# A change to a kernel

A Trainium2 kernel in raw Bass. Each change is traced through the code before it is run; then its result is given, and at the end why.

## The inputs

From the reference program:

~~~python
kernel_name = 'mk_gnn_resnorm_d2_gnn_r8_f88b37'
~~~

The reference program's inputs, by name, type and shape:

~~~text
x: float32 [6250, 256]
src: int32 [100000]
dst: int32 [100000]
edge_type_500: int32 [100000]
L0_gnn_relation_emb: float32 [500, 256]
L0_gnn_msg_w: float32 [4, 64, 64]
L0_gnn_msg_b: float32 [4, 64]
L0_gnn_upd_w: float32 [4, 64, 64]
L0_gnn_upd_b: float32 [4, 64]
L0_gnn_gate_w: float32 [1, 256]
L0_gnn_gate_b: float32 [1]
L1_gnn_W1l: float32 [256, 256]
L1_gnn_b1l: float32 [256]
L1_gnn_W1r: float32 [256, 256]
L1_gnn_W2l: float32 [256, 256]
L1_gnn_b2l: float32 [256]
L1_gnn_W2r: float32 [256, 256]
~~~

## The kernel

This version passes the check below. Parts that the changes do not touch are left out, as marked.

~~~python
from contextlib import ExitStack
import concourse.bass as bass
from concourse import mybir
F32 = mybir.dt.float32
F32R = mybir.dt.float32r
BF16 = mybir.dt.bfloat16
F16 = mybir.dt.float16
I32 = mybir.dt.int32
ALU = mybir.AluOpType
ACT = mybir.ActivationFunctionType
AX_X = mybir.AxisListType.X
P = 128
WINDOW = 48
# ... lines 14 to 39 left out
def gnn_program(nc, x, src, dst, typ, rel, msg_w, msg_b, upd_w, upd_b, gate_w, gate_b,
                W1l, b1l, W1r, W2l, b2l, W2r, out):
    N, D = x.shape
# ... lines 43 to 45 left out
    DH = D // P
# ... lines 47 to 53 left out
    NG = ceil_div(NCH, GC)
    EB = ceil_div(NG * GC, P)
# ... lines 56 to 58 left out
    WD = max(1, round(DENSE * NG / (SG * DW)))
# ... lines 60 to 69 left out
    AGGW = NB * P + max(WINDOW, WIDE, SGW)
# ... lines 71 to 87 left out
    with ExitStack() as ctx:
# ... lines 89 to 92 left out
        bank = [ctx.enter_context(nc.psum_tensor(f"bank{i}", [P, 512], F32)) for i in range(8)]
# ... lines 94 to 96 left out
        agg = arena[:, 0:DH * AGGW].rearrange("p (h n) -> p h n", h=DH)
# ... lines 98 to 112 left out
        def lent_rows(name, rows=P, widths=pass0_w):
            at = sum(w for n, w in list(widths.items())[:list(widths).index(name)])
            return rows_arena[0:rows, at:at + widths[name]]
        type_idx = sb("type_idx", [P, EB * P], I32)
# ... lines 117 to 147 left out
        def lent(name, rows=P):
            at = sum(w for n, w in list(arena_w.items())[:list(arena_w).index(name)])
            return arena[0:rows, at:at + arena_w[name]]
# ... lines 151 to 252 left out
        with nc.Block() as block:
# ... lines 254 to 277 left out
            def _(act):
# ... lines 279 to 288 left out
                for a in (1, 2):
                    act.wait_ge(s_edges[a], 16 * n_edge_dmas)
                    act.copy(rawf[:, a, :], raw[:, a, :]).then_inc(s_rawf[a], 1)
                for a in (1, 2):
                    act.wait_ge(s_edgeT[a], EB)
                    for b in range(0, EB, 4):
                        n = min(4, EB - b) * P
                        last = act.copy((dst_f if a == 1 else type_idx)[:, b * P:b * P + n],
                                        bank[2 * a + b // 4][:, 0:n])
                    last.then_inc(s_dst_cp if a == 1 else s_type_cp, 1)
                for i, n in enumerate(w_order):
                    act.wait_ge(s_wT, i + 1)
                    ps = turned_bank[:, :]
                    for ih in range(DH):
                        o = wT[n][:, ih, :]
                        v = ps[:, ih * D:(ih + 1) * D]
# ... lines 305 to 307 left out
                        last = act.copy(o, v)
# ... lines 309 to 314 left out
            def _(pool):
                done = [0]
                def step(ins):
                    done[0] += 1
                    ins.then_inc(s_pool, 1)
                    pool.wait_ge(s_pool, done[0])
# ... lines 321 to 372 left out
                step(pool.memset(agg, 0.0))
            @block.vector
            def _(dve):
                done = [0]
                def step(ins):
                    done[0] += 1
                    ins.then_inc(s_v, 1)
                    dve.wait_ge(s_v, done[0])
# ... lines 381 to 398 left out
                def window_base():
# ... lines 400 to 404 left out
                    step(dve.tensor_scalar(least[:, 1, :], least[:, 0, :], SLOPE, -float(SLACK), ALU.mult, ALU.add))
                    step(dve.tensor_scalar(least[:, 2, :], least[:, 1, :], 2.0 * SLACK, None, ALU.add))
                    step(dve.tensor_tensor(least[:, 0, :], base0[0:1, :], least[:, 1, :], ALU.is_lt))
                    step(dve.tensor_tensor(least[:, 1, :], base0[0:1, :], least[:, 2, :], ALU.is_gt))
                    step(dve.tensor_tensor(least[:, 0, :], least[:, 0, :], least[:, 1, :], ALU.add))
                    step(dve.tensor_reduce(small[0:1, 3:4], least[:, 0, :], AX_X, ALU.add))
# ... lines 411 to 425 left out
                    step(dve.tensor_reduce(small[:, 0:1], outside[:, :, :].rearrange("p a c -> p (a c)"), AX_X, ALU.add))
                    from_first = outside[:, 0, 0:NDP]
                    step(dve.tensor_tensor(from_first, dst_f[:, C0:C0 + NDP], chunk_first[:], ALU.subtract))
                    step(dve.scalar_tensor_tensor(out=src_dst_key[:], in0=idx_f[:, 1, :], scalar=float(CHUNK_W),
                                                  in1=from_first, op0=ALU.mult, op1=ALU.add))
# ... lines 431 to 437 left out
                    step(dve.tensor_reduce(small[:, 4:5], chunk_out[:, :, :].rearrange("p a c -> p (a c)"), AX_X, ALU.add))
                    step(dve.tensor_tensor(small[:, 0:1], small[:, 0:1], small[:, 4:5], ALU.add))
# ... lines 440 to 448 left out
                    step(dve.tensor_reduce(small[0:1, 5:6], chunk_row[:, :, :].rearrange("p a c -> p (a c)"), AX_X, ALU.add))
                    step(dve.tensor_tensor(small[0:1, 0:1], small[0:1, 0:1], small[0:1, 5:6], ALU.add))
                    dve.tensor_tensor(small[0:1, 0:1], small[0:1, 0:1], small[0:1, 3:4], ALU.add).then_inc(s_viol, 1)
                def window_rounds():
                    dve.wait_ge(s_violT, 1)
                    step(dve.tensor_scalar(small[:, 1:2], bank[6][:, 510:511], 1.0, None, ALU.min))
                    dve.tensor_scalar(rounds_int[:, :], small[0:1, 1:2], float(ROUNDS - 1), 1.0, ALU.mult, ALU.add)
                    dve.tensor_scalar(base_step[:, :], small[:, 1:2], float(WINDOW), None, ALU.mult)
                    step(dve.tensor_scalar(small[:, 2:3], small[:, 1:2], -1.0, 1.0, ALU.mult, ALU.add))
# ... lines 458 to 460 left out
                def logits():
                    dve.wait_ge(s_gate_in, 1)
                    step(dve.tensor_reduce(gate[:, 2, :], rel_rest[:, :, 0:D], AX_X, ALU.add))
                    dve.tensor_scalar(gate[:, 0, :], gate[:, 2, :], gate_bias[:, 0:1], None, ALU.add).then_inc(s_logit, 1)
                def gates():
                    dve.wait_ge(s_exp, 1)
                    step(dve.tensor_scalar(gate[:, 2, :], gate[:, 1, :], 1.0, None, ALU.add))
# ... lines 468 to 531 left out
                    if i == at_first:
                        pe.wait_ge(s_dst_cp, 1)
                        pe.wait_ge(s_wT_cp, 6)
                        pe.matmul(bank[6][:, 0:NG], ones[0:1, :], dst_f[0:1, 0:NG * GC:GC],
                                  start=True, stop=True)
                        pe.matmul(bank[0][:, 0:NDP], ones[0:1, :], dst_f[0:1, C0:C0 + NDP],
                                  start=True, stop=True).then_inc(s_first, 1)
                    if i == at_viol:
                        pe.wait_ge(s_viol, 2)
                        pe.wait_ge(s_first_cp, 1)
                        pe.matmul(bank[6][:, 510:511], ones[:, :], small[:, 0:1], start=True, stop=True).then_inc(s_violT, 1)
        setup.close()
# ... lines 544 to 551 stand in the diff
                    lent_rows("types_h", RP).bitcast(F16).rearrange("p (r e) -> p r e", r=2),
                    lent_rows("msg").rearrange("p (r c f) -> p r c f", r=2, c=GC))
        def fetch_weight(name, tile, fetched):
            with nc.Block() as block:
                @block.sync
                def _(sp):
                    sp.dma_start(tile[:, :, :], weights[name][:, :, :]).then_inc(fetched, 16)
                    sp.wait_ge(fetched, 16)
        def edge_pass(k):
            first = k == 0
            ring = RING0 if first else RING
            table = table0 if first else tables[k - 1]
            width = TW if first else D
            with ExitStack() as tmp, ExitStack() as rctx:
# ... lines 566 to 587 left out
                else:
# ... lines 589 to 591 left out
                    hT = sb(f"hT{k}", [P, 2, DH, P], F32, tmp)
                    s_h = [lsem(f"s_h{i}") for i in range(HB)]
                    s_hT = lsem("s_hT")
                    s_hT_cp = lsem("s_hTcp")
                    s_z = lsem("s_z")
                    s_z_add = lsem("s_zadd")
                    s_fetched = lsem("s_fetched")
                    pass_sems += s_h + [s_hT, s_hT_cp, s_z, s_z_add, s_fetched]
                    w_r = sb(f"w_r{k}", [P, DH, D], F32, tmp)
                    fetch_weight(Wr, w_r, s_fetched)
                    z_at = [[b for b in range(NB) if b * NG // NB == g] for g in range(NG)]
# ... lines 603 to 606 left out
                with nc.Fori(0, rounds) as _round:
                    with nc.Block() as block:
# ... lines 609 to 620 left out
                        def _(sp):
# ... lines 622 to 630 left out
                            else:
                                for b in range(NB):
                                    if b >= HB:
                                        sp.wait_ge(s_hT, b - HB + 1)
# ... lines 635 to 638 left out
                        def _(act):
                            if first:
                                for g in range(NG):
# ... lines 642 to 644 left out
                                    act.copy(types_h[:, g % 2, :], types_i[:, g % 3, :]).then_inc(s_types_h, 1)
                            else:
                                for b in range(NB):
                                    act.wait_ge(s_hT, b + 1)
                                    if b >= 2:
                                        act.wait_ge(s_z, b - 1)
                                    act.copy(hT[:, b % 2, :, :].rearrange("p h n -> p (h n)"),
                                             bank[6][:, 0:D]).then_inc(s_hT_cp, 1)
                        @block.vector
                        def _(dve):
# ... lines 655 to 692 left out
                            def add_window(g):
# ... lines 694 to 696 left out
                                at = dve.value_load(base_int[0:1, g:g + 1], min_val=0, max_val=N - 1)
                                ps = seg_bank[g % 2][:, 0:DH * WINDOW].rearrange("p (h w) -> p h w", h=DH)
                                if first:
                                    dst_row = seg_row[:, bass.ds(at, WINDOW)]
                                    dve.tensor_tensor(dst_row, dst_row,
                                                      seg_bank[g % 2][0:SETW, DH * WINDOW:(DH + 1) * WINDOW], ALU.add)
                                dst_cols = agg[:, :, bass.ds(at, WINDOW)]
                                dve.tensor_tensor(dst_cols, dst_cols, ps, ALU.add).then_inc(s_add, 1)
                            def z_add(b):
                                dve.wait_ge(s_z, b + 1)
                                dve.tensor_tensor(node_rows[:, b, :], bank[7][:, 0:D], bias[bl][:, :],
                                                  ALU.add).then_inc(s_z_add, 1)
# ... lines 709 to 718 left out
                            else:
                                window_hots(0)
                                zb = 0
                                for g in range(NG):
                                    if g + 1 < NG:
                                        window_hots(g + 1)
                                    for b in z_at[g]:
# ... lines 726 to 730 left out
                            dve.tensor_scalar(base_cur[:, :], base_cur[:, :], base_step[:, 0:1], None,
                                              ALU.add).then_inc(s_add, 1)
                            dve.wait_ge(s_add, NG + 1)
                        @block.tensor
                        def _(pe):
# ... lines 736 to 768 left out
                            def z_turn(b):
                                n = P if b < NFULL else NREM
                                pe.wait_ge(s_h[b % HB], 16 * (b // HB + 1))
                                if b >= 1:
                                    pe.wait_ge(s_hT_cp, b)
# ... lines 774 to 776 left out
                                last.then_inc(s_hT, 1)
                            def z_product(b):
                                pe.wait_ge(s_hT_cp, b + 1)
                                if b >= 1:
                                    pe.wait_ge(s_z_add, b)
                                for h in range(DH):
                                    last = pe.matmul(bank[7][:, 0:D], hT[:, b % 2, h, :], w_r[:, h, :],
                                                     start=(h == 0), stop=(h == DH - 1))
                                last.then_inc(s_z, 1)
# ... lines 786 to 791 left out
                            else:
                                for g in range(NG):
                                    for b in z_at[g]:
# ... lines 795 to 801 left out
        def node_stage(k):
            first, final = k == 0, k == 3
            Wl = ("msg", "W1l", "W2l", "W2l")[k]
            dest = out if final else tables[k]
            norm = first or final
            with ExitStack() as tmp:
# ... lines 808 to 824 left out
                s_vec, s_vT, s_vT_cp, s_o, s_y = (lsem(n) for n in ("s_vec", "s_vT", "s_vTcp", "s_o", "s_y"))
                s_c, s_var, s_std, s_ready = (lsem(n) for n in ("s_c", "s_var", "s_std", "s_ready"))
# ... lines 827 to 829 left out
                s_x1 = [lsem(f"s_x1{i}") for i in range(RB)] if final else []
                spans = [(b, min(BATCH, NB - b)) for b in range(0, NB, BATCH)]
                with nc.Block() as block:
                    @block.sync
                    def _(sp):
# ... lines 835 to 842 left out
                        if final:
                            for b in range(NB):
                                if b >= RB:
                                    sp.wait_ge(s_y, b - RB + 1)
# ... lines 847 to 850 left out
                    def _(act):
# ... lines 852 to 856 left out
                        def finish(i):
                            b0, n = spans[i]
                            if norm:
# ... lines 860 to 862 left out
                        for b in range(NB):
                            if first:
# ... lines 865 to 867 left out
                                act.copy(vT[:, b % 2, :], bank[2 + b % 2][:, 0:D]).then_inc(s_vT_cp, 1)
                            if not norm:
                                act.wait_ge(s_y, b + 1)
                                act.activation(node_rows[:, b, :], node_rows[:, b, :], ACT.Relu).then_inc(s_ready, 1)
# ... lines 872 to 874 left out
                    def _(pool):
                        total = 0
                        for i, (b0, n) in enumerate(spans):
                            if not final:
                                pool.wait_ge(s_a, b0 + n)
                                pool.memset(agg[:, :, b0 * P:(b0 + n) * P], 0.0).then_inc(s_clear, 1)
                            pool.wait_ge(s_ready, b0 + n)
                            total += rows_out(pool, dest, node_rows[:, b0:b0 + n], b0, n, s_store)
                        pool.wait_ge(s_store, 16 * total)
                        if not final:
                            pool.wait_ge(s_clear, len(spans))
                    @block.vector
                    def _(dve):
                        done = [0]
                        def step(ins):
                            track(ins)
                            dve.wait_ge(s_c, done[0])
# ... lines 892 to 906 left out
                        def take(b):
                            dve.wait_ge(s_a, b + 1)
                            ps = bank[b % 2][:, 0:D]
                            if first:
                                if b >= 2:
                                    dve.wait_ge(s_vT, b - 1)
                                step(dve.scalar_tensor_tensor(out=vec[:, b % 2, :], in0=bias["msg"][:, :],
                                                              scalar=s_sum[:, b:b + 1], in1=ps,
                                                              op0=ALU.mult, op1=ALU.add))
                                dve.scalar_tensor_tensor(out=vec[:, b % 2, :], in0=vec[:, b % 2, :],
                                                         scalar=ddst[:, b:b + 1], in1=node_rows[:, b, :],
                                                         op0=ALU.mult, op1=ALU.add).then_inc(s_vec, 1)
                            else:
                                ins = dve.scalar_tensor_tensor(out=node_rows[:, b, :], in0=ps,
                                                               scalar=rdeg[:, b:b + 1], in1=node_rows[:, b, :],
                                                               op0=ALU.mult, op1=ALU.add)
                                if final:
# ... lines 924 to 927 left out
                                    step(dve.tensor_tensor(node_rows[0:n, b, :], node_rows[0:n, b, :],
                                                           x1_in[0:n, b % RB, :], ALU.add))
                                    dve.sem_inc(s_y, 1)
                                    moments(b)
                                else:
                                    ins.then_inc(s_y, 1)
                        def give(b):
                            dve.wait_ge(s_o, b + 1)
                            ps = bank[4 + b % 2][:, 0:D]
                            step(dve.tensor_tensor(node_rows[:, b, :], ps, node_rows[:, b, :], ALU.add))
                            dve.sem_inc(s_y, 1)
                            step(dve.tensor_tensor(node_rows[:, b, :], node_rows[:, b, :], bias["upd"][:, :], ALU.add))
# ... lines 940 to 943 left out
                        def variance(i):
                            b0, n = spans[i]
                            dve.wait_ge(s_c, done[0])
                            step(dve.tensor_scalar(std[:, 0, b0:b0 + n], mv[:, b0:b0 + n, 1], LN_EPS, None, ALU.add))
                            dve.sem_inc(s_var, 1)
                        def normalise(i):
# ... lines 950 to 952 left out
                            for b in range(b0, b0 + n):
                                dve.tensor_scalar(node_rows[:, b, :], node_rows[:, b, :], mv[:, b, 0:1],
                                                  std[:, 2, b:b + 1], ALU.subtract, ALU.mult).then_inc(s_ready, 1)
# ... lines 956 to 969 left out
                        elif final:
# ... lines 971 to 983 left out
                    def _(pe):
# ... lines 985 to 989 left out
                        def product(b):
                            if b >= 2:
                                pe.wait_ge(s_vec if first else (s_a_free if final else s_y), b - 1)
                            for h in range(DH):
                                last = pe.matmul(bank[b % 2][:, 0:D], agg[:, h, b * P:(b + 1) * P], w_l[:, h, :],
# ... lines 995 to 1004 left out
                        def update(b):
                            pe.wait_ge(s_vT_cp, b + 1)
                            if b >= 2:
                                pe.wait_ge(s_y, b - 1)
# ... lines 1009 to 1024 left out
        def one_round_layer(k):
            first, final = k == 0, k == 3
            norm = first or final
            ring = RING0 if first else RING
            table = table0 if first else tables[k - 1]
            dest = out if final else tables[k]
            width = TW if first else D
            Wl = ("msg", "W1l", "W2l", "W2l")[k]
            WORK = WORK0 if first else WORK1
            groups = NG if first else G0
            units = 0 if first else WD * NB
            unit_slot = [3 + u * (groups - 3 - EARLY - (WD - 1)) // units + u // NB for u in range(units)]
            added_slot = [unit_slot[NB * (w + 1) - 1] + 1 for w in range(0 if first else WD)]
# ... lines 1038 to 1044 stand in the diff
            last_window, last_dense = [], []
            for b in range(NB):
                last_window.append(max([w for w in range(windows) if first_dst_at_least(GW * w) < P * (b + 1)
                                        and (first or dst_below(GW * w) > P * b)], default=-1))
                last_dense.append(max([w for w in range(len(added_slot)) if
                                       first_dst_at_least(G0 + SG * DW * w) < P * (b + 1)], default=-1))
            ready = [max(last_quad(last_window[b]) + TURN + 1 if last_window[b] >= 0 else 0, added_slot[last_dense[b]] + 1 if last_dense[b] >= 0 else 0) for b in range(NB)]
            order = sorted(range(NB), key=lambda b: (ready[b], b))
            start = []
            for j, b in enumerate(order):
                start.append(max([ready[b]] + ([start[j - 1] + (3 if first else 1)] if j else []) +
                                 ([start[j - WORK] + 10] if j >= WORK and norm else [])))
            slots = max(start[-1] + (7 if first else 8), groups + TURN)
            def at(slot, after):
                return [j for j in range(NB) if start[j] + after == slot]
            def z_at(slot):
                return [j for j in range(0 if first else NB) if max(0, start[j] - 2) == slot]
# ... lines 1062 to 1083 left out
            with ExitStack() as tmp:
# ... lines 1085 to 1098 left out
                s_c, s_a, s_take, s_y, s_var, s_std, s_ready = (
                    lsem(n) for n in ("s_c", "s_a", "s_take", "s_y", "s_var", "s_std", "s_ready"))
                s_work = [lsem(f"s_work{i}") for i in range(WORK)] if norm else []
# ... lines 1102 to 1121 left out
                    staged = sb("staged", [P, STAGES, NB, CHUNK_W], BF16, tmp)
                    s_count_hot, s_count, s_staged, s_counted, s_zeroed, s_type_last = (
                        lsem(n) for n in ("s_count_hot", "s_count", "s_staged", "s_counted", "s_zeroed", "s_type_last"))
                    s_count_out = [lsem(f"s_count_out{i}") for i in range(COUNT_BUFS)]
                    s_rdeg, s_ddst, s_vT, s_vT_cp, s_o = (
                        lsem(n) for n in ("s_rdeg", "s_ddst", "s_vT", "s_vTcp", "s_o"))
                else:
                    rows = lent_rows("rows", P, late_w).rearrange("p (r c f) -> p r c f", r=ring, c=GC)
                    row_pairs = sb(f"row_pairs{k}", [P, ROW_PAIRS, 2, GC, D], F32R, tmp)
                    hot = (rel_pairs_all[:, :, :, :].rearrange("p k a f -> p (k a f)")[:, 0:HOTS * GC * WIDE]
                           .rearrange("p (r c w) -> p r c w", r=HOTS, c=GC))
                    bl = "b1l" if k == 1 else "b2l"
# ... lines 1134 to 1140 stand in the diff
                    h_pairs = sb(f"h_pairs{k}", [P, HALVES, 2, HALF, D], F32R, tmp)
                    wide_counts = sb(f"wide_counts{k}", [P, HALVES, DW, HALF, SGW], F32R, tmp)
                    s_h = [lsem(f"s_h{i}") for i in range(ceil_div(NB, HTILE))]
                    s_tile = [lsem(f"s_tile{i}") for i in range(ATILES)]
                    s_hT, s_hT_cp, s_z = (lsem(n) for n in ("s_hT", "s_hTcp", "s_z"))
                    s_row_hi, s_row_lo = lsem("s_row_hi"), lsem("s_row_lo")
                    s_half_hi, s_half_lo, s_wide, s_tile_read, s_half_used, s_dense_added = (
                        lsem(n) for n in ("s_half_hi", "s_half_lo", "s_wide", "s_tile_read", "s_half_used", "s_dense_added"))
                seg_bank = [bank[4], bank[4]] if first else [bank[4], bank[5]]
                turned = bank[5][:, 0:3 * P] if first else bank[1][:, 0:2 * P]
                relation_bank = [bank[0], bank[1], bank[7]]
# ... lines 1152 to 1158 stand in the diff
                    return work[:, j % WORK, :]
                def tile_of(u):
                    return u // NB * TPW + u % NB // HTILE
                def batch_dmas(i):
                    return out_dmas(i * HTILE, min(HTILE, NB - i * HTILE))
                with nc.Block() as block:
                    @block.gpsimd
                    def _(pool):
                        for g in range(groups):
                            if g >= ring:
                                pool.wait_ge(s_free if first else s_row_lo, g - ring + 1)
                            for c in range(chunks_of(g)):
# ... lines 1171 to 1175 left out
                            for i, c in enumerate(pool_rel(g)):
                                col = g * GC + c
                                pool.indirect_dma_start(
                                    out=rel_rows[:, g % ring, i, :], out_offset=None, in_=table_rel[:, :],
                                    in_offset=bass.IndirectOffsetOnAxis(ap=type_idx[:, col:col + 1], axis=0),
                                ).then_inc(s_rows[g % ring], 16)
                    @block.sync
                    def _(sp):
# ... lines 1184 to 1199 left out
                        def store(j):
                            sp.wait_ge(s_ready, j + 1)
                            n, b = rows_of(j), order[j]
                            sp.dma_start(dest[b * P:b * P + n, :], node_tile(j)[0:n, :]).then_inc(s_store[j % WORK], 16)
# ... lines 1204 to 1227 left out
                        if not first:
                            sp.dma_start(w_l[:, :, :], weights[Wl][:, :, :]).then_inc(s_weights, 16)
                            sp.dma_start(w_r[:, :, :], weights[Wr][:, :, :]).then_inc(s_weights, 16)
# ... lines 1231 to 1233 left out
                        for s in range(slots):
# ... lines 1235 to 1239 left out
                                        store_counts(i // SGC)
                            else:
                                if s == 0:
                                    load_batch(0)
                                    for t in range(ATILES):
                                        load_tile(t)
                                    for i in range(1, len(s_h)):
                                        load_batch(i)
                                for t in range(ATILES, WD * TPW):
                                    if max(half_slot[v] for v in range(len(half_slot)) if tile_of_half(v) == t - ATILES) == s:
                                        load_tile(t)
                            if norm:
# ... lines 1252 to 1258 stand in the diff
                        for i in range(COUNT_BUFS if first else 0):
                            sp.wait_ge(s_count_out[i], 16 * len(range(i, 2 * WD * DW, COUNT_BUFS)))
                    @block.scalar
                    def _(act):
                        def type_offs(g):
                            lo, hi = made_edges(g)
                            n = hi - lo
                            if n:
                                act.wait_ge(s_types[g % TYPES], 16 * (g // TYPES + 1))
                                if g >= 1:
                                    act.wait_ge(s_type_hot, g)
                                n = (chunks_of(g) - len(pool_rel(g))) * P
# ... lines 1271 to 1276 left out
                        def type_hots(g):
                            lo, hi = made_edges(g)
                            n = (chunks_of(g) - len(pool_rel(g))) * P
                            if hi > lo:
                                if g >= 2:
                                    act.wait_ge(s_rel_mm, products(g - 1))
                                for kk in range(ACT_HOTS):
                                    last = act.activation(type_hot[:, g % 2, kk, 0:n], type_off[:, kk, 0:n], ACT.Relu,
                                                          bias=ones[0:RP, 0:1], scale=-1.0)
                                last.then_inc(s_type_hot, 1)
                        def row_highs(g):
# ... lines 1288 to 1290 left out
                            act.copy(row_pairs[:, g % ROW_PAIRS, 0, :, :], rows[:, g % ring, :, :]).then_inc(s_row_hi, 1)
                        def half_highs(v):
# ... lines 1293 to 1298 left out
                            act.copy(h_pairs[:, v % HALVES, 0, 0:n, :], h_res[:, b:b + n, :]).then_inc(s_half_hi, 1)
                            act.wait_ge(s_tile[t % ATILES], 16 * (t // ATILES + 1))
                            act.copy(wide_counts[:, v % HALVES, :, 0:n, :],
# ... lines 1302 to 1305 left out
                        def evacuate(slot):
                            for w in [w for w in range(windows) if last_quad(w) + (2 if first else 1) == slot]:
                                act.wait_ge(s_seg, last_quad(w) + 1)
                                if w >= 2:
                                    act.wait_ge(s_turned, w - 1)
                                act.copy(window_sum[:, w % 2, 0:sum_cols],
                                         seg_bank[w % 2][:, 0:sum_cols]).then_inc(s_evac, 1)
                        def stage_count(i):
# ... lines 1314 to 1316 left out
                            for h, (lo, hi) in enumerate(halves):
                                last = act.copy(staged[:, i % STAGES, lo:hi, :].rearrange("p b w -> p (b w)"),
# ... lines 1319 to 1327 left out
                        for s in range(slots):
                            if first:
                                evacuate(s)
                                for b in at(s, 4):
# ... lines 1332 to 1336 left out
                                for b in at(s, 1):
                                    act.wait_ge(s_rdeg, b + 1)
                                    act.activation(ddst[:, b:b + 1], rdeg[:, b:b + 1], ACT.Sqrt).then_inc(s_ddst, 1)
                                for i in counts_at(2 * s):
                                    stage_count(i)
                                for b in at(s, 2):
                                    act.wait_ge(s_vT, b + 1)
                                    if b >= 2:
                                        act.wait_ge(s_o, b - 1)
                                    act.copy(vT[:, b % 2, :], vec_bank).then_inc(s_vT_cp, 1)
                                if s + 2 < NG:
                                    type_hots(s + 2)
                            if not first:
                                if s == 0:
# ... lines 1351 to 1372 stand in the diff
                        def track(ins):
                            done[0] += 1
                            ins.then_inc(s_c, 1)
                        def step(ins):
                            track(ins)
                            dve.wait_ge(s_c, done[0])
                        if first:
                            dve.memset(types_i, 0)
                            step(dve.memset(msg, 0.0))
                            step(dve.memset(msg[:, :, :, D + 1], 1.0))
                            step(dve.memset(count[:], 0.0))
                            dve.memset(work[:], 0.0).then_inc(s_start, 1)
# ... lines 1385 to 1395 left out
                        def message(g, c):
# ... lines 1397 to 1402 left out
                            if c in pool_rel(g):
                                relation = rel_rows[:, g % ring, pool_rel(g).index(c), 0:D + 1]
# ... lines 1405 to 1423 left out
                        def add_window(w):
# ... lines 1425 to 1428 left out
                            if first:
                                dst_row = seg_row[0:2, bass.ds(at_col, WIDE)]
                                dve.tensor_tensor(dst_row, dst_row, turned[0:2, DH * P:(DH + 1) * P], ALU.add)
                            dst_cols = agg[:, :, bass.ds(at_col, WIDE)]
                            dve.tensor_tensor(dst_cols, dst_cols,
                                              turned[:, 0:DH * P].rearrange("p (h w) -> p h w", h=DH),
                                              ALU.add).then_inc(s_add, 1)
# ... lines 1436 to 1442 left out
                        def count_add(i):
# ... lines 1444 to 1458 left out
                            for h, (lo, hi) in enumerate(halves):
                                cols = count[:, (q + h) % COUNT_BUFS, 0:hi - lo, bass.ds(at_col, CHUNK_W)]
                                last = dve.tensor_tensor(cols, cols, staged[:, i % STAGES, lo:hi, :], ALU.add)
# ... lines 1462 to 1473 left out
                        def add_dense(w):
                            dve.wait_ge(s_half_used, (w + 1) * HPW)
                            if windows_now[0]:
                                dve.wait_ge(s_add, windows_now[0])
                            for q in range(DW):
                                g = G0 + SG * (DW * w + q)
                                at_col = dve.value_load(base_int[0:1, g:g + 1], min_val=0, max_val=N - 1)
                                for h in range(DH):
                                    cols = agg[:, h, bass.ds(at_col, SGW)]
                                    last = dve.tensor_tensor(cols, cols, bank[2 + h][:, q * SGW:(q + 1) * SGW], ALU.add)
                                    track(last)
                                dve.wait_ge(s_c, done[0])
                            dve.sem_inc(s_dense_added, 1)
                        def degrees(b):
                            dve.wait_ge(s_a, b + 1)
                            dve.tensor_copy(s_sum[:, b:b + 1], pick_bank[:, 0:1])
                            step(dve.tensor_scalar(degs[:, b:b + 1], pick_bank[:, 1:2], 1.0, None, ALU.max))
                            dve.reciprocal(rdeg[:, b:b + 1], degs[:, b:b + 1]).then_inc(s_rdeg, 1)
                        def clear(b):
# ... lines 1493 to 1499 stand in the diff
                                if b >= 2:
                                    dve.wait_ge(s_vT, b - 1)
                                step(dve.scalar_tensor_tensor(out=vec[:, b % 2, :], in0=bias["msg"][:, :],
                                                              scalar=s_sum[:, b:b + 1], in1=ps,
                                                              op0=ALU.mult, op1=ALU.add))
                                dve.scalar_tensor_tensor(out=vec[:, b % 2, :], in0=vec[:, b % 2, :],
                                                         scalar=ddst[:, b:b + 1], in1=node_tile(b),
                                                         op0=ALU.mult, op1=ALU.add).then_inc(s_take, 1)
                            else:
                                dve.wait_ge(s_z, b + 1)
                                other = bias[bl][:, :]
                                if final:
                                    dve.wait_ge(s_work[b % WORK], 16 * (b // WORK + 1))
                                    other = node_tile(b)
                                elif b >= WORK:
                                    dve.wait_ge(s_store[b % WORK], 16 * (b // WORK))
# ... lines 1516 to 1522 stand in the diff
                                dve.sem_inc(s_y, 1)
                            if not final:
                                clear(order[b])
                        def give(b):
                            dve.wait_ge(s_o, b + 1)
                            y = node_tile(b)
                            step(dve.tensor_tensor(y, vec_bank, y, ALU.add))
                            dve.sem_inc(s_y, 1)
                            step(dve.tensor_tensor(y, y, bias["upd"][:, :], ALU.add))
                        def moments(b):
                            step(dve.bn_stats(stats[:, b % 2, :], node_tile(b)))
                            step(dve.bn_aggr(mv[:, b, :], stats[:, b % 2, :]))
                            step(dve.tensor_scalar(mv[:, b, 1:2], mv[:, b, 1:2], LN_EPS, None, ALU.add))
                            dve.reciprocal(rstd[:, 0, b:b + 1], mv[:, b, 1:2]).then_inc(s_var, 1)
                        def normalise(b):
                            dve.wait_ge(s_std, b + 1)
                            dve.tensor_scalar(node_tile(b), node_tile(b), mv[:, b, 0:1], rstd[:, 1, b:b + 1],
                                              ALU.subtract, ALU.mult).then_inc(s_ready, 1)
# ... lines 1541 to 1550 left out
                        for s in range(slots):
                            if first:
                                if s < NG:
                                    message(s, 0)
                                for b in at(s, 1):
# ... lines 1556 to 1560 left out
                                for b in at(s, 3):
# ... lines 1562 to 1566 left out
                                for b in at(s, 1):
                                    take(b)
                                if s < NG:
                                    message(s, 3)
                                    window_hots(s)
                                if s + 2 < NG:
                                    type_last(s + 2)
                                for i in counts_at(2 * s - 1):
                                    count_add(i)
                                for i in counts_at(2 * s + 3):
                                    count_hots(i)
                                for w in turned_at(s):
                                    add_window(w)
# ... lines 1580 to 1589 stand in the diff
                                    half_lows(v)
                                for w in turned_at(s):
                                    add_window(w)
                            if not first:
                                for b in at(s, 1):
                                    take(b)
                                    if final:
                                        moments(b)
                            if norm:
                                for b in at(s, 4 if first else 6):
                                    normalise(b)
                        dve.wait_ge(s_c, done[0])
                    @block.tensor
                    def _(pe):
# ... lines 1604 to 1667 left out
                                pe.wait_ge(s_half_lo, v + 1)
                                pe.wait_ge(s_wide, v + 1)
                            if b == 0 and w:
                                pe.wait_ge(s_dense_added, w)
                            for h in range(DH):
                                for part in range(2):
                                    last = pe.matmul(bank[2 + h][:, 0:DW * SGW],
                                                     h_pairs[:, v % HALVES, part, b % HALF, h * P:(h + 1) * P],
                                                     wide_counts[:, v % HALVES, :, b % HALF, :],
                                                     start=(b == 0 and part == 0), stop=(b == NB - 1 and part == 1))
                            if b == NB - 1 or b % HALF == HALF - 1:
                                last.then_inc(s_half_used, 1)
                        def z_turn(j):
                            i = order[j] // HTILE
                            pe.wait_ge(s_h[i], 16 * batch_dmas(i))
# ... lines 1683 to 1697 stand in the diff
                            b = order[j]
                            if j == 0 and not first:
                                pe.wait_ge(s_weights, 32)
                            if last_window[b] >= 0:
                                pe.wait_ge(s_add, last_window[b] + 1)
                            if last_dense[b] >= 0:
                                pe.wait_ge(s_dense_added, last_dense[b] + 1)
                            if first:
                                if windows_turned:
                                    pe.wait_ge(s_add, windows_turned)
                                if j >= 1:
# ... lines 1709 to 1718 stand in the diff
                            pe.wait_ge(s_take, b + 1)
                            for h in range(DH):
                                last = pe.transpose(vec_bank[:, h * P:(h + 1) * P],
                                                    vec[:, b % 2, h * P:(h + 1) * P], ident[:])
                            last.then_inc(s_vT, 1)
                        def update(b):
                            pe.wait_ge(s_vT_cp, b + 1)
                            for h in range(DH):
                                last = pe.matmul(vec_bank, vT[:, b % 2, h * P:(h + 1) * P],
                                                 wT["upd"][:, h, :], start=(h == 0), stop=(h == DH - 1))
                            last.then_inc(s_o, 1)
                        windows_turned, picked = 0, 0
                        for s in range(slots):
                            if first:
# ... lines 1733 to 1741 left out
                                for b in at(s, 2):
# ... lines 1743 to 1749 left out
                                for b in at(s, 0):
                                    product(b, windows_turned)
                                    picked = b + 1
                                for b in at(s, 2):
                                    update(b)
                            else:
                                for j in z_at(s):
# ... lines 1757 to 1764 left out
                                for j in at(s, 0):
# ... lines 1766 to 1795 left out
~~~

## The check

Each version is built for the chip and then run in the instruction-level simulator with its race detector on. The run must end, and the outputs must be finite and agree with the reference within bounds. A version can fail by a data race, a semaphore race, a deadlock, NaN or inf, wrong values, a read of memory that it has not written, or a refusal by the build. The simulator fills memory that was never written with NaN and refuses most reads of bytes that still belong to an earlier tile.

## Change 1, to the kernel above

~~~diff
--- before.py
+++ after.py
@@ -544,8 +544,13 @@
         def end_of_stage(of_pool_dmas, sems):
             for s in of_pool_dmas:
                 nc.gpsimd.dma_reset(range(s.num, s.num + 1))
-            for s in sems:
-                nc.gpsimd.sem_clear(s)
+            numbers = sorted(s.num for s in sems)
+            firsts = [n for n in numbers if n - 1 not in numbers]
+            for n in firsts:
+                end = n
+                while end in numbers:
+                    end += 1
+                nc.gpsimd.sem_clear(range(n, end))
             nc.all_engine_barrier()
         def pass0_tiles():
             return (lent_rows("types_i", RP).bitcast(I32).rearrange("p (r e) -> p r e", r=3),
@@ -1038,7 +1043,8 @@
             windows = ceil_div(groups, GW)
             def last_quad(w):
                 return min(groups, GW * (w + 1)) - 1
-            TURN = 3 if first else 2
+            TURN = 3
+            HT = 3
             HOTS = MSGS if first else 4
             def turned_at(slot):
                 return [w for w in range(windows) if last_quad(w) + TURN == slot]
@@ -1134,7 +1140,7 @@
                     Wr = "W1r" if k == 1 else "W2r"
                     w_l, w_r = wT["msg"], wT["upd"]
                     s_weights = lsem("s_weights")
-                    hT = type_idx[:, 0:2 * D].bitcast(F32).rearrange("p (r f) -> p r f", r=2)
+                    hT = type_idx[:, 0:HT * D].bitcast(F32).rearrange("p (r f) -> p r f", r=HT)
                     h_res = lent_rows("h_res", P, late_w).rearrange("p (b f) -> p b f", b=NB)
                     count_tile = (lent_rows("count_tile", P, late_w).bitcast(BF16)
                                   .rearrange("p (t w b c) -> p t w b c", t=ATILES, w=DW, b=HTILE))
@@ -1152,7 +1158,9 @@
                 vec_bank = bank[6][:, D:2 * D]
                 pick_bank = bank[5][:, 3 * P:3 * P + 2]
                 sum_cols = D + 2 if first else D
-                sum_bank = bank[6] if first else bank[0]
+                def sum_bank(j):
+                    return bank[6] if first else bank[(0, 7)[j % 2]]
+                turned_h = bank[6][:, 0:D]
                 def rows_full(g):
                     return 16 * sum(chunks_of(i) + len(pool_rel(i)) for i in range(g % ring, g + 1, ring))
                 def node_tile(j):
@@ -1252,7 +1260,7 @@
                                 for j in range(NB):
                                     if max(0, start[j] - 2) == s:
                                         load_work(j)
-                            for j in at(s, 6 if first else 7 if norm else 2):
+                            for j in at(s, 6 if first else 7 if norm else 3):
                                 store(j)
                         for i in range(min(WORK, NB)):
                             sp.wait_ge(s_store[i], 16 * len(range(i, NB, WORK)))
@@ -1351,22 +1359,20 @@
                                     row_highs(0)
                                 if s + 1 < groups:
                                     row_highs(s + 1)
+                                evacuate(s)
+                                for j in z_at(s):
+                                    act.wait_ge(s_hT, j + 1)
+                                    if j >= HT:
+                                        act.wait_ge(s_z, j - HT + 1)
+                                    act.copy(hT[:, j % HT, :], turned_h).then_inc(s_hT_cp, 1)
+                                for b in at(s, 2) if not final else []:
+                                    act.wait_ge(s_y, b + 1)
+                                    act.activation(node_tile(b), node_tile(b), ACT.Relu).then_inc(s_ready, 1)
                                 for v in halves_at(s):
                                     half_highs(v)
-                                for j in z_at(s):
-                                    act.wait_ge(s_hT, j + 1)
-                                    if j >= 2:
-                                        act.wait_ge(s_z, j - 1)
-                                    act.copy(hT[:, j % 2, :], bank[6][:, 0:D]).then_inc(s_hT_cp, 1)
                             if final:
                                 for b in at(s, 5):
                                     sqrt_var(b)
-                            elif not first:
-                                for b in at(s, 1):
-                                    act.wait_ge(s_y, b + 1)
-                                    act.activation(node_tile(b), node_tile(b), ACT.Relu).then_inc(s_ready, 1)
-                            if not first:
-                                evacuate(s)
                     @block.vector
                     def _(dve):
                         done = [0]
@@ -1493,7 +1499,7 @@
                             dve.memset(agg[:, :, b * P:(b + 1) * P], 0.0)
                         def take(b):
                             dve.wait_ge(s_a, b + 1)
-                            ps = sum_bank[:, 0:D]
+                            ps = sum_bank(b)[:, 0:D]
                             if first:
                                 dve.wait_ge(s_ddst, b + 1)
                                 dve.wait_ge(s_work[b % WORK], 16 * (b // WORK + 1))
@@ -1516,7 +1522,7 @@
                                 step(dve.scalar_tensor_tensor(out=node_tile(b), in0=ps,
                                                               scalar=rdeg[:, order[b]:order[b] + 1], in1=other,
                                                               op0=ALU.mult, op1=ALU.add))
-                                step(dve.tensor_tensor(node_tile(b), node_tile(b), bank[7][:, 0:D], ALU.add))
+                                step(dve.tensor_tensor(node_tile(b), node_tile(b), sum_bank(b)[:, D:2 * D], ALU.add))
                                 dve.sem_inc(s_take, 1)
                                 if final:
                                     step(dve.tensor_tensor(node_tile(b), node_tile(b), bias[bl][:, :], ALU.add))
@@ -1580,10 +1586,10 @@
                                 for b in at(s, 3):
                                     moments(b)
                             else:
+                                if s in added_slot:
+                                    add_dense(added_slot.index(s))
                                 if s + 1 < groups:
                                     row_lows(s + 1)
-                                if s in added_slot:
-                                    add_dense(added_slot.index(s))
                                 if s + HOTS - 1 < groups:
                                     window_hots(s + HOTS - 1)
                                 for v in halves_at(s):
@@ -1683,15 +1689,15 @@
                             if j >= 1:
                                 pe.wait_ge(s_hT_cp, j)
                             for h in range(DH):
-                                last = pe.transpose(bank[6][:, h * P:(h + 1) * P],
+                                last = pe.transpose(turned_h[:, h * P:(h + 1) * P],
                                                     h_res[:, order[j], h * P:(h + 1) * P], ident[:])
                             last.then_inc(s_hT, 1)
                         def z_product(j):
                             pe.wait_ge(s_hT_cp, j + 1)
-                            if j >= 1:
-                                pe.wait_ge(s_take, j)
+                            if j >= 2:
+                                pe.wait_ge(s_take, j - 1)
                             for h in range(DH):
-                                last = pe.matmul(bank[7][:, 0:D], hT[:, j % 2, h * P:(h + 1) * P], w_r[:, h, :],
+                                last = pe.matmul(sum_bank(j)[:, D:2 * D], hT[:, j % HT, h * P:(h + 1) * P], w_r[:, h, :],
                                                  start=(h == 0), stop=(h == DH - 1))
                             last.then_inc(s_z, 1)
                         def product(j, windows_turned):
@@ -1709,10 +1715,12 @@
                                     pe.wait_ge(s_rdeg, j)
                                 pe.matmul(pick_bank, seg_row[0:2, b * P:(b + 1) * P], ident[0:2, 0:2],
                                           start=True, stop=True)
-                            if j >= 1:
-                                pe.wait_ge(s_y if first else s_take, j)
+                            if first and j >= 1:
+                                pe.wait_ge(s_y, j)
+                            if not first and j >= 2:
+                                pe.wait_ge(s_take, j - 1)
                             for h in range(DH):
-                                last = pe.matmul(sum_bank[:, 0:D], agg[:, h, b * P:(b + 1) * P],
+                                last = pe.matmul(sum_bank(j)[:, 0:D], agg[:, h, b * P:(b + 1) * P],
                                                  w_l[:, h, :], start=(h == 0), stop=(h == DH - 1))
                             last.then_inc(s_a, 1)
                         def turn(b):
~~~

### Trace

1. Hunks in order.
 - `end_of_stage`: per-semaphore `sem_clear` becomes one clear per run of consecutive numbers.
 - `TURN` becomes 3 for later layers; `HT = 3` is added.
 - `hT` is a three-slot view of `type_idx[:, 0:HT * D]`.
 - `sum_bank` becomes a function: bank 6 for the first layer, else banks 0 and 7 by parity; `turned_h` is `bank[6][:, 0:D]`.
 - Store for non-norm layers moves from start+2 to start+3.
 - ACT slot order: evacuate, hT copies, Relu (now start+2), half highs.
 - `take` reads both halves of `sum_bank(b)`.
 - DVE: `add_dense` before `row_lows`.
 - PE: `z_turn` uses `turned_h`; `z_product` writes `sum_bank(j)[:, D:2 * D]`; both products wait two items back on `s_take`.

2. Semaphore clears. For numbers 40, 41, 42, 50, `firsts` is [40, 50] and the loops give range(40, 43) and range(50, 51). Only listed semaphores fall inside a range, so no foreign one is cleared. `nc.all_engine_barrier()` still follows, and what precedes the call is unchanged. The adjacent `dma_reset(range(s.num, s.num + 1))` shows that ranges are an operand form on this engine; whether `sem_clear` takes one is not printed. This is a small build risk.

3. Width of D. `vec_bank = bank[6][:, D:2 * D]` needs 2D ≤ 512. `turned` of `3 * P` columns holds `DH * P` columns plus one more block of P, which fits DH = 2. So D = 256, and each of banks 0 and 7 is filled exactly by two 256-column fp32 halves.

4. Does the third `hT` slot fit? `type_idx` is `[P, EB * P]`, so 768 columns need EB ≥ 6; the old view needed EB ≥ 4. The ACT copies use `bank[2 * a + b // 4]`, with a = 1 and 2 on banks 2-3 and 4-5, so EB may reach 8. The lines giving NCH are left out. The two-bank split is room for EB above 4, but does not prove 6. This remains a real build risk. As to live data, `type_idx` is read by `pool_rel(g)` gathers, whose tables belong to the first layer, and `hT` is built only in the else branch of later layers. Each slot is written by `act.copy(hT[:, j % HT, :], turned_h)` before `z_product(j)` reads it, by `pe.wait_ge(s_hT_cp, j + 1)`.

5. The `hT` ring. Copies j = 0, 1, 2 wait only for `s_hT`. Copy 3 writes slot 0 and waits `s_z` ≥ 1, which is z_product(0), its last reader. Copy 10 waits `s_z` ≥ 8, which is z_product(7), also slot 1. The single PSUM buffer `turned_h` is protected separately: `z_turn(j)` waits `s_hT_cp` ≥ j, so copy j-1 has read bank 6. This closes.

6. Could PE overwrite a sum half before DVE reads it, or touch the same bank meanwhile? Items 0 and 1 go to banks 0 and 7 with no `s_take` wait, and nothing older in this layer uses them. Item 2 returns to bank 0: both `z_product(2)` and `product(2)` wait `s_take` ≥ 1. In `take(0)` the two reads are inside `step`, and `dve.sem_inc(s_take, 1)` follows the completion wait of the second. For item 9, both wait `s_take` ≥ 8, meaning take(7), same bank 7. `take(j)` reads only after `s_a` ≥ j+1 and `s_z` ≥ j+1, hence after both writers of its bank. The neighbour's writes are in the other bank. No collision follows.

7. Do two groups in one bank break accumulation? The Trainium skill's PSUM page says a starting matmul clears the written bits of the whole bank, not its data, and that an open group in the same bank would then lose its partial sum. `z_product` issues h = 0 and h = 1 adjacently, as does `product`. PE matmuls complete in program order by the skill's PSUM page, so one group is finished before the other starts. The data of the finished half remains. Either order of the two is right.

8. Operands. In `take`, the first instruction has `ps` in PSUM and `other` in SBUF; the second has the node tile in SBUF and one PSUM half. Each has one PSUM tensor input, which is legal. Item indices agree: the non-first `take(b)` receives j from `at`, uses `order[b]` for the degree, and `sum_bank(b)` matches `sum_bank(j)`.

9. ACT reordering: can a hT copy now block a half that PE needs first? PE's later-layer slot begins with `for j in z_at(s):`, where the turning belongs; the body is left out. With turning first in the slot, PE needs only earlier ACT slots before it. The copy for j also waits z_product(j-3); since starts rise by at least one, product(j-3) lies no later than start[j]-3, and the wait is weaker than before. In the clamped slot 0, starts 0, 1, 2 would give at most three copies, none of which waits on `s_z`. `half_highs` then follows. `evacuate(s)` waits for the segment product of slot s-1, whose inputs come from earlier slots. No cycle is visible.

10. TURN. With last_quad = 5, evacuation is slot 6, `add_window` slot 8, and ready at least 9. `product` waits `s_add` at `last_window[b] + 1`, so the data order does not rest on slots. `slots` uses `groups + TURN`, so the last window at groups-1 is added in slot groups+2, the final one included. The two `window_sum` buffers keep `act.wait_ge(s_turned, w - 1)`. The PE turn line itself is left out.

11. DVE reordering. `add_dense(w)` at `added_slot` waits for `s_half_used`, which PE raises in the previous slot. That PE slot's segment product uses row lows made one slot ahead, so `row_lows(s + 1)` is not among its needs. `s_add` at `windows_now[0]` counts windows already issued by DVE. This closes.

12. Relu and store. `take` at start+1 raises `s_y`; Relu at start+2 waits it and raises `s_ready`; the store at start+3 waits `s_ready`. The last store is within start+8. Reuse of a work slot waits `s_store[b % WORK]`. Even with only two slots, item j+2 would be taken at DVE slot start[j]+3 at the earliest, after that slot's `half_lows`, so SP loads before the store need nothing after the take. `at(s, 2) if not final else []` parses as the loop's iterable; the final layer keeps its own path through `sqrt_var`.

13. First layer: `sum_bank(j)` is bank 6, its wait is still `s_y` ≥ j under `first and j >= 1`, and TURN was already 3. Its behaviour is unchanged.

14. Weighing: the riskiest new access is PE refilling bank 0 or 7 two items later, closed by `pe.wait_ge(s_take, j - 1)` against the increment after `take`'s second read. Two build doubts remain: the 768-column view of `type_idx`, and the range operand of `sem_clear`. The printed lines give no failure, so the forecast is a pass.

Verdict before the run: it passes the check (chance of passing: 78 in 100).

### Result

The version passed the check. It also gave the right result on a Trainium2 chip.

## Why change 1 passed

A near version failed with a data race:

~~~text
PsumBankConflict: PSUM bank conflict (core 0): PE WRITE(bank6) and the earlier Activation READ(bank6) both use PSUM bank 6, partitions 0-31, and nothing orders them: the earlier instruction is Activation instruction #2246 and engine PE is only synchronized with Activation instructions through #2243.
Prior Instruction I-36242 : ACT TensorCopy wait:S[s_z_f1]>=4 out=[dt.float32@type_idx_set:[[896, 128], [1, 256]]] in=[dt.float32@bank6_set:[[512, 128], [1, 256]]]  update:S[s_hTcp_f1]++1
[cut]
~~~

From that version to this one:

~~~diff
--- before.py
+++ after.py
@@ -1161,6 +1161,5 @@
                 def sum_bank(j):
                     return bank[6] if first else bank[(0, 7)[j % 2]]
-                def turned_h(j):
-                    return bank[6][:, j % 2 * D:j % 2 * D + D]
+                turned_h = bank[6][:, 0:D]
                 def rows_full(g):
                     return 16 * sum(chunks_of(i) + len(pool_rel(i)) for i in range(g % ring, g + 1, ring))
@@ -1366,5 +1365,5 @@
                                     if j >= HT:
                                         act.wait_ge(s_z, j - HT + 1)
-                                    act.copy(hT[:, j % HT, :], turned_h(j)).then_inc(s_hT_cp, 1)
+                                    act.copy(hT[:, j % HT, :], turned_h).then_inc(s_hT_cp, 1)
                                 for b in at(s, 2) if not final else []:
                                     act.wait_ge(s_y, b + 1)
@@ -1688,8 +1687,8 @@
                             i = order[j] // HTILE
                             pe.wait_ge(s_h[i], 16 * batch_dmas(i))
-                            if j >= 2:
-                                pe.wait_ge(s_hT_cp, j - 1)
+                            if j >= 1:
+                                pe.wait_ge(s_hT_cp, j)
                             for h in range(DH):
-                                last = pe.transpose(turned_h(j)[:, h * P:(h + 1) * P],
+                                last = pe.transpose(turned_h[:, h * P:(h + 1) * P],
                                                     h_res[:, order[j], h * P:(h + 1) * P], ident[:])
                             last.then_inc(s_hT, 1)
~~~

The easiest place to break was `turned_h`, the single half of bank 6 that PE fills with each transposed `h_res` tile and ACT copies into `hT`. The new three-slot `hT` ring lets copies run further ahead, but bank 6 may not be written while ACT still reads it. `z_turn(j)` keeps that with `if j >= 1:` and `pe.wait_ge(s_hT_cp, j)`, so copy j-1 has finished before the transpose writes.

The near version alternated halves of bank 6 and waited `s_hT_cp` at `j - 1`, one copy less. Its message names an ACT read of bank 6 with `S[s_z_f1]>=4`; by `s_z, j - HT + 1` that is copy j = 6, reading columns 0 to 255. The PE write is likely `z_turn(7)`, into the other half: it waited `s_hT_cp` ≥ 6, which covers copies 0 to 5 only, in line with PE being synchronized through #2243 and not #2246. Here `z_turn(7)` waits for 7.

The rule is that PE and ACT may not touch one PSUM bank in the same quadrant unordered, even at disjoint columns. The PSUM skill page states it, and the message reports it by bank and partitions 0-31.

The trace in hindsight. The forecast was right. Step 5 decided it: "`z_turn(j)` waits `s_hT_cp` ≥ j, so copy j-1 has read bank 6."

Step 14 ranked the bank 0 and 7 refill as riskiest; the near run failed on bank 6 instead. The message settles step 4's doubt: `type_idx` has a partition step of 896, so EB = 7 and 768 columns fit. Step 2's range-operand doubt is settled by the pass. Steps 9, 10 and 11 rested partly on left-out PE lines, step 6's claim about older users of banks 0 and 7 on left-out lines, and step 12's "two slots" on an unprinted `WORK1`. The trace did not check where `z_product` stands in the PE slot relative to `product`, since those lines are left out.

To carry over. When a buffer between PE and ACT gains slots, check that every PE write still waits for the ACT read of the whole PSUM bank; two halves of one bank do not make two independent buffers.
